# Length of the PE keep-busy matmul run between the first value projection and the first probability transposes

A Trainium2 kernel in raw Bass, reviewed for correctness before it was run.

## The reference

~~~python
import numpy as np
import jax
import jax.numpy as jnp
def _softmax(x, axis=-1):
    return jax.nn.softmax(x, axis=axis)
def _gelu(x):
    return jax.nn.gelu(x, approximate=True)
def _silu(x):
    return jax.nn.silu(x)
def _sigmoid(x):
    return jax.nn.sigmoid(x)
def _layernorm(x, axis=-1, eps=1e-05):
    m = jnp.mean(x, axis=axis, keepdims=True)
    v = jnp.var(x, axis=axis, keepdims=True)
    return (x - m) / jnp.sqrt(v + eps)
def _scatter_add(tgt, idx, src, axis=0):
    return tgt.at[idx].add(src)
def _segment_sum(src, seg, n):
    return jax.ops.segment_sum(src, seg, n)
kernel_name = 'mk_flamingo_gated_d1_seqx_r8_055a3b'
def setup_inputs(seed: int=0):
    np.random.seed(seed)
    _w = jnp.asarray
    def _rec_inputs():
        import jax
        import jax.numpy as jnp
        _rk = jax.random.key(seed)
        x = -4.161e-06 + 1 * jax.random.normal(jax.random.fold_in(_rk, 1), (4, 256, 256), jnp.float32)
        _lenS = 256 - jax.random.randint(jax.random.fold_in(_rk, 7), (4,), 0, max(1, 256 // 4) + 1, jnp.int32)
        _lenS2 = 256 - jax.random.randint(jax.random.fold_in(_rk, 8), (4,), 0, max(1, 256 // 4) + 1, jnp.int32)
        _ctx_2048P = jax.random.normal(jax.random.fold_in(_rk, 11), (4, 16, 256), jnp.float32)
        _ctx_2048c = jax.random.dirichlet(jax.random.fold_in(_rk, 511), 0.3 * jnp.ones((16,), jnp.float32), (4, 256))
        _ctx_2048t = jnp.einsum('bsk,bkd->bsd', _ctx_2048c, _ctx_2048P)
        _ctx_2048t = _ctx_2048t * jax.lax.rsqrt(jnp.mean(jnp.square(_ctx_2048t)) + 1e-12) * 0.953939
        ctx_2048 = -0.000192764 + 0.999654 * (_ctx_2048t + 0.3 * jax.random.normal(jax.random.fold_in(_rk, 611), (4, 256, 256), jnp.float32))
        _g = jax.random.normal(jax.random.fold_in(_rk, 9001), (2, 1), jnp.float32)
        _g = jnp.sign(_g) * jnp.maximum(jnp.abs(_g), 1.0) + (_g == 0) * 1.0
        g_xattn = _g[0]
        g_ffn = _g[1]
        return (x, ctx_2048, g_xattn, g_ffn)
    x, ctx_2048, g_xattn, g_ffn = _rec_inputs()
    def _L0_xattn_setup():
        import jax, jax.numpy as jnp
        import numpy as np
        FP8_MAX = 448.0
        EPS = 1e-05
        def _fp8_roundtrip(x):
            return x.astype(jnp.float8_e4m3fn).astype(jnp.float32)
        def _div_clamp_fp8(x, scale):
            y = jnp.clip(x.astype(jnp.float32) / scale, -FP8_MAX, FP8_MAX)
            y = y.astype(jnp.bfloat16).astype(jnp.float32)
            return _fp8_roundtrip(y)
        def _ln(x, w, b):
            mu = jnp.mean(x, axis=-1, keepdims=True)
            var = jnp.mean(jnp.square(x - mu), axis=-1, keepdims=True)
            return (x - mu) * jax.lax.rsqrt(var + EPS) * w + b
        def _fp8_linear_pertensor(x, wq, w_scale, in_scale):
            xq = _div_clamp_fp8(x, in_scale)
            return jnp.einsum('bsi,oi->bso', xq * in_scale, wq) * w_scale
        def _gqa(q, k, v):
            scale = 1.0 / np.sqrt(q.shape[-1])
            scores = jnp.einsum('bsghd,btgd->bghst', q, k) * scale
            p = jax.nn.softmax(scores, axis=-1)
            return jnp.einsum('bghst,btgd->bsghd', p, v)
        key = jax.random.key(seed)
        ks = jax.random.split(key, 8)
        B, S, SC, H, NH, G, D = (2, 256, 64, 256, 16, 8, 128)
        def qw(k, out_f, in_f):
            w = jax.random.normal(k, (out_f, in_f), jnp.float32) * 0.02
            sc = jnp.max(jnp.abs(w)) / FP8_MAX
            return (_fp8_roundtrip(w / sc), sc.astype(jnp.float32))
        wq, wq_s = qw(ks[0], NH * D, H)
        wqx, wqx_s = qw(ks[1], NH * D, H)
        wk, wk_s = qw(ks[2], G * D, H)
        wv, wv_s = qw(ks[3], G * D, H)
        wproj, wp_s = qw(ks[4], H, 2 * NH * D)
        return {'hidden_states': jax.random.normal(ks[5], (B, S, H), jnp.float32), 'cond': jax.random.normal(ks[6], (B, SC, H), jnp.float32), 'ln_w': jnp.ones((H,), jnp.float32), 'ln_b': jnp.zeros((H,), jnp.float32), 'wq': wq, 'wq_scale': wq_s, 'q_in_scale': jnp.full((H,), 0.05, jnp.float32), 'wqx': wqx, 'wqx_scale': wqx_s, 'qx_in_scale': jnp.full((H,), 0.05, jnp.float32), 'wk': wk, 'wk_scale': wk_s, 'k_in_scale': jnp.full((H,), 0.05, jnp.float32), 'wv': wv, 'wv_scale': wv_s, 'v_in_scale': jnp.full((H,), 0.05, jnp.float32), 'w_kv_x': jax.random.normal(ks[7], (2 * G * D, H), jnp.float32) * 0.02, 'qln_w': jnp.ones((D,), jnp.float32), 'qln_b': jnp.zeros((D,), jnp.float32), 'kln_w': jnp.ones((D,), jnp.float32), 'kln_b': jnp.zeros((D,), jnp.float32), 'qxln_w': jnp.ones((D,), jnp.float32), 'qxln_b': jnp.zeros((D,), jnp.float32), 'kxln_w': jnp.ones((D,), jnp.float32), 'kxln_b': jnp.zeros((D,), jnp.float32), 'wproj': wproj, 'proj_w_scale': wp_s, 'proj_in_scale': jnp.asarray(0.05, jnp.float32), 'proj_smooth': jnp.full((2 * NH * D,), 0.05, jnp.float32)}
    _L0_xattn_all = _L0_xattn_setup()
    _L0_xattn_in = {k: v for k, v in _L0_xattn_all.items() if k in ('ln_w', 'ln_b', 'wq', 'wq_scale', 'q_in_scale', 'wqx', 'wqx_scale', 'qx_in_scale', 'wk', 'wk_scale', 'k_in_scale', 'wv', 'wv_scale', 'v_in_scale', 'w_kv_x', 'qln_w', 'qln_b', 'kln_w', 'kln_b', 'qxln_w', 'qxln_b', 'kxln_w', 'kxln_b', 'wproj', 'proj_w_scale', 'proj_in_scale', 'proj_smooth')}
    del _L0_xattn_all
    def _L0_ffn_setup():
        import jax, jax.numpy as jnp
        import numpy as np
        E, TOPK, H, I = (8, 2, 256, 512)
        SOFTCAP = 30.0
        key = jax.random.key(seed)
        ks = jax.random.split(key, 5)
        s = 1.0 / np.sqrt(H)
        si = 1.0 / np.sqrt(I)
        return {'hidden_states': jax.random.normal(ks[0], (4, 256, H), jnp.float32), 'w_gate': jax.random.normal(ks[1], (H, E), jnp.float32) * s, 'w1': jax.random.normal(ks[2], (E, H, I), jnp.float32) * s, 'w3': jax.random.normal(ks[3], (E, H, I), jnp.float32) * s, 'w2': jax.random.normal(ks[4], (E, I, H), jnp.float32) * si}
    _L0_ffn_all = _L0_ffn_setup()
    _L0_ffn_in = {k: v for k, v in _L0_ffn_all.items() if k in ('w_gate', 'w1', 'w3', 'w2')}
    del _L0_ffn_all
    return {'x': x, 'ctx_2048': ctx_2048, 'g_xattn': g_xattn, 'g_ffn': g_ffn, 'L0_xattn_ln_w': _L0_xattn_in['ln_w'], 'L0_xattn_ln_b': _L0_xattn_in['ln_b'], 'L0_xattn_wq': _L0_xattn_in['wq'], 'L0_xattn_wq_scale': _L0_xattn_in['wq_scale'], 'L0_xattn_q_in_scale': _L0_xattn_in['q_in_scale'], 'L0_xattn_wqx': _L0_xattn_in['wqx'], 'L0_xattn_wqx_scale': _L0_xattn_in['wqx_scale'], 'L0_xattn_qx_in_scale': _L0_xattn_in['qx_in_scale'], 'L0_xattn_wk': _L0_xattn_in['wk'], 'L0_xattn_wk_scale': _L0_xattn_in['wk_scale'], 'L0_xattn_k_in_scale': _L0_xattn_in['k_in_scale'], 'L0_xattn_wv': _L0_xattn_in['wv'], 'L0_xattn_wv_scale': _L0_xattn_in['wv_scale'], 'L0_xattn_v_in_scale': _L0_xattn_in['v_in_scale'], 'L0_xattn_w_kv_x': _L0_xattn_in['w_kv_x'], 'L0_xattn_qln_w': _L0_xattn_in['qln_w'], 'L0_xattn_qln_b': _L0_xattn_in['qln_b'], 'L0_xattn_kln_w': _L0_xattn_in['kln_w'], 'L0_xattn_kln_b': _L0_xattn_in['kln_b'], 'L0_xattn_qxln_w': _L0_xattn_in['qxln_w'], 'L0_xattn_qxln_b': _L0_xattn_in['qxln_b'], 'L0_xattn_kxln_w': _L0_xattn_in['kxln_w'], 'L0_xattn_kxln_b': _L0_xattn_in['kxln_b'], 'L0_xattn_wproj': _L0_xattn_in['wproj'], 'L0_xattn_proj_w_scale': _L0_xattn_in['proj_w_scale'], 'L0_xattn_proj_in_scale': _L0_xattn_in['proj_in_scale'], 'L0_xattn_proj_smooth': _L0_xattn_in['proj_smooth'], 'L0_ffn_w_gate': _L0_ffn_in['w_gate'], 'L0_ffn_w1': _L0_ffn_in['w1'], 'L0_ffn_w3': _L0_ffn_in['w3'], 'L0_ffn_w2': _L0_ffn_in['w2']}
def reference(x, ctx_2048, g_xattn, g_ffn, L0_xattn_ln_w, L0_xattn_ln_b, L0_xattn_wq, L0_xattn_wq_scale, L0_xattn_q_in_scale, L0_xattn_wqx, L0_xattn_wqx_scale, L0_xattn_qx_in_scale, L0_xattn_wk, L0_xattn_wk_scale, L0_xattn_k_in_scale, L0_xattn_wv, L0_xattn_wv_scale, L0_xattn_v_in_scale, L0_xattn_w_kv_x, L0_xattn_qln_w, L0_xattn_qln_b, L0_xattn_kln_w, L0_xattn_kln_b, L0_xattn_qxln_w, L0_xattn_qxln_b, L0_xattn_kxln_w, L0_xattn_kxln_b, L0_xattn_wproj, L0_xattn_proj_w_scale, L0_xattn_proj_in_scale, L0_xattn_proj_smooth, L0_ffn_w_gate, L0_ffn_w1, L0_ffn_w3, L0_ffn_w2):
    import jax
    import jax.numpy as jnp
    def _L0_xattn_ref(hidden_states, cond, ln_w, ln_b, wq, wq_scale, q_in_scale, wqx, wqx_scale, qx_in_scale, wk, wk_scale, k_in_scale, wv, wv_scale, v_in_scale, w_kv_x, qln_w, qln_b, kln_w, kln_b, qxln_w, qxln_b, kxln_w, kxln_b, wproj, proj_w_scale, proj_in_scale, proj_smooth):
        import jax, jax.numpy as jnp
        import numpy as np
        FP8_MAX = 448.0
        EPS = 1e-05
        def _fp8_roundtrip(x):
            return x.astype(jnp.float8_e4m3fn).astype(jnp.float32)
        def _div_clamp_fp8(x, scale):
            y = jnp.clip(x.astype(jnp.float32) / scale, -FP8_MAX, FP8_MAX)
            y = y.astype(jnp.bfloat16).astype(jnp.float32)
            return _fp8_roundtrip(y)
        def _ln(x, w, b):
            mu = jnp.mean(x, axis=-1, keepdims=True)
            var = jnp.mean(jnp.square(x - mu), axis=-1, keepdims=True)
            return (x - mu) * jax.lax.rsqrt(var + EPS) * w + b
        def _fp8_linear_pertensor(x, wq, w_scale, in_scale):
            xq = _div_clamp_fp8(x, in_scale)
            return jnp.einsum('bsi,oi->bso', xq * in_scale, wq) * w_scale
        def _gqa(q, k, v):
            scale = 1.0 / np.sqrt(q.shape[-1])
            scores = jnp.einsum('bsghd,btgd->bghst', q, k) * scale
            p = jax.nn.softmax(scores, axis=-1)
            return jnp.einsum('bghst,btgd->bsghd', p, v)
        b, s, _ = hidden_states.shape
        sc = cond.shape[1]
        d = qln_w.shape[0]
        nh = wq.shape[0] // d
        g = wk.shape[0] // d
        hpg = nh // g
        ln_out = _ln(hidden_states, ln_w, ln_b)
        q = _fp8_linear_pertensor(ln_out, wq, wq_scale, q_in_scale).reshape(b, s, g, hpg, d)
        q = _ln(q, qln_w, qln_b)
        k = _fp8_linear_pertensor(ln_out, wk, wk_scale, k_in_scale).reshape(b, s, g, d)
        k = _ln(k, kln_w, kln_b)
        v = _fp8_linear_pertensor(ln_out, wv, wv_scale, v_in_scale).reshape(b, s, g, d)
        core = _gqa(q, k, v).reshape(b, s, nh * d)
        qx = _fp8_linear_pertensor(ln_out, wqx, wqx_scale, qx_in_scale).reshape(b, s, g, hpg, d)
        qx = _ln(qx, qxln_w, qxln_b)
        kvx = jnp.einsum('bsi,oi->bso', cond, w_kv_x)
        kx, vx = jnp.split(kvx, 2, axis=-1)
        kx = _ln(kx.reshape(b, sc, g, d), kxln_w, kxln_b)
        vx = vx.reshape(b, sc, g, d)
        xout = _gqa(qx, kx, vx).reshape(b, s, nh * d)
        cat = jnp.concatenate([core, xout], axis=-1)
        catq = _div_clamp_fp8(cat, proj_smooth)
        return jnp.einsum('bsi,oi->bso', catq, wproj) * (proj_in_scale * proj_w_scale)
    def _L0_ffn_ref(hidden_states, w_gate, w1, w3, w2):
        import jax, jax.numpy as jnp
        import numpy as np
        E, TOPK, H, I = (8, 2, 256, 512)
        SOFTCAP = 30.0
        orig_shape = hidden_states.shape
        x = hidden_states.reshape(-1, H)
        logits = x @ w_gate
        logits = SOFTCAP * jnp.tanh(logits / SOFTCAP)
        probs = jax.nn.softmax(logits, axis=-1)
        _, idx = jax.lax.top_k(probs, TOPK)
        mask = jax.nn.one_hot(idx, E, dtype=probs.dtype).sum(-2)
        weights = probs * mask
        out = jnp.zeros_like(x)
        for e in range(E):
            h = jax.nn.silu(x @ w1[e]) * (x @ w3[e])
            out = out + h @ w2[e] * weights[:, e:e + 1]
        return out.reshape(orig_shape)
    x = x + jnp.tanh(g_xattn[0]) * _L0_xattn_ref(_layernorm(x, axis=-1), ctx_2048, L0_xattn_ln_w, L0_xattn_ln_b, L0_xattn_wq, L0_xattn_wq_scale, L0_xattn_q_in_scale, L0_xattn_wqx, L0_xattn_wqx_scale, L0_xattn_qx_in_scale, L0_xattn_wk, L0_xattn_wk_scale, L0_xattn_k_in_scale, L0_xattn_wv, L0_xattn_wv_scale, L0_xattn_v_in_scale, L0_xattn_w_kv_x, L0_xattn_qln_w, L0_xattn_qln_b, L0_xattn_kln_w, L0_xattn_kln_b, L0_xattn_qxln_w, L0_xattn_qxln_b, L0_xattn_kxln_w, L0_xattn_kxln_b, L0_xattn_wproj, L0_xattn_proj_w_scale, L0_xattn_proj_in_scale, L0_xattn_proj_smooth)
    x = x + jnp.tanh(g_ffn[0]) * _L0_ffn_ref(_layernorm(x, axis=-1), L0_ffn_w_gate, L0_ffn_w1, L0_ffn_w3, L0_ffn_w2)
    return x
_drawn_inputs = setup_inputs
def setup_inputs(seed=0):
    import zlib
    import numpy as np
    out = dict(_drawn_inputs(seed))
    spreads = {'L0_xattn_ln_w': (1.0, 0.6),
     'L0_xattn_ln_b': (0.0, 0.1),
     'L0_xattn_q_in_scale': (0.05000000074505806, 0.6),
     'L0_xattn_qx_in_scale': (0.05000000074505806, 0.6),
     'L0_xattn_k_in_scale': (0.05000000074505806, 0.6),
     'L0_xattn_v_in_scale': (0.05000000074505806, 0.6),
     'L0_xattn_qln_w': (1.0, 0.6),
     'L0_xattn_qln_b': (0.0, 0.8),
     'L0_xattn_kln_w': (1.0, 0.6),
     'L0_xattn_kln_b': (0.0, 0.8),
     'L0_xattn_qxln_w': (1.0, 0.6),
     'L0_xattn_qxln_b': (0.0, 0.773),
     'L0_xattn_kxln_w': (1.0, 0.6),
     'L0_xattn_kxln_b': (0.0, 0.8),
     'L0_xattn_proj_smooth': (0.05000000074505806, 0.2)}
    factors = {}
    for name, (base, spread) in spreads.items():
        noise = np.random.default_rng([zlib.crc32(name.encode()), seed]).standard_normal(out[name].shape)
        drawn = base * np.exp(spread * noise) if base else spread * noise
        out[name] = jnp.asarray(drawn.astype(out[name].dtype))
    for name, factor in factors.items():
        out[name] = (out[name] * factor).astype(out[name].dtype)
    return out
~~~

## The kernel before

This version passed the check below.

Parts that the change does not touch are left out, as marked.

~~~python
from collections import namedtuple
from contextlib import ExitStack
import concourse.bass as bass
from concourse import mybir
P = 128
F32, F32R = mybir.dt.float32, mybir.dt.float32r
BF16, F16, I16 = mybir.dt.bfloat16, mybir.dt.float16, mybir.dt.int16
ALU = mybir.AluOpType
ACT = mybir.ActivationFunctionType
AX = mybir.AxisListType.X
EPS = 1e-5
FP8_MAX = 448.0
GRID = 2.0 ** -8
CLIP = FP8_MAX * GRID
ROUND7 = 1.5 * 2.0 ** 23 * 2.0 ** 7
ROWS = 1.5 * 2.0 ** 23 * P
C_LNW, C_LNB, C_INS, C_HLN, C_SMOOTH, C_SCAL = 0, 2, 4, 12, 20, 52
N_COLS = 60
S_WQ, S_WQX, S_WK, S_WV, S_PROJ, S_PIN, S_GX, S_GF = range(8)
CAP = 30.0
TOP = 2
EARLY, EARLY_AT = 1184, 33416
Route = namedtuple("Route", "gate_w table ones before bias cap top top_i top_f pick chosen gap fgate bank "
                            "row_cleared e_loaded gw_loaded hat_stored sums_begun tables_cast f_gated gap_ready ranked places_set")
def attention(nc, x, ctxT, wT, wkvT, wpT, cols, eye, w_gate, tables, firsts, acc, attn_gate, ident, col, half, spare, row_norm,
              route, x_hat, out, expert_w, early, w1, w3, w2):
    B, S, H = x.shape
    T = B * S
    NT = T // P
    KT = H // P
    ST = S // P
    D = P
    G = 8
    BLK = 8 * D
    NC_C = 6
    HC = 2 * S
    es = ExitStack()
    with es:
        def sb(name, shape, dt=F32):
            return es.enter_context(nc.sbuf_tensor(name, shape, dt))
        def sem(name):
            return es.enter_context(nc.semaphore(name))
        def bank(name):
            return es.enter_context(nc.psum_tensor(name, [P, 512], F32))
# ... lines 45 to 59 left out
        QN = 2 * ST * NC_C * D
# ... lines 61 to 98 left out
        t_bank = [bank("t_0"), route.bank]
        o_bank, acc_bank = bank("o_bank"), bank("acc_bank")
        cols_loaded = sem("cols_loaded")
        x_loaded = [sem(f"x_loaded_{c}") for c in range(3)]
# ... lines 103 to 136 left out
        U = B * G
        CENTRED = (NC_C + 1, NC_C - 1)
        SCALES = ((0, 1, 2, 3, 4, 4, 5, None), (0, 1, 2, 3, 5, None, 7, 7))
        pt_bank, hd_bank = t_bank
        E = route.gate_w.shape[2]
        T_LANE, T_PLACE, T_BEFORE = firsts[0], firsts[4], firsts[-1]
        xnT = [start[:, b * KT * S:(b + 1) * KT * S].rearrange("p (k t) -> p k t", k=KT) for b in range(B)]
        HATS = [range(2 * b, 2 * b + 2) for b in range(B - 1)] + [range(NT - 2, NT - 1), range(NT - 1, NT)]
        RANKED = (range(0, NT - 2 * ST), range(NT - 2 * ST, NT - ST), range(NT - ST, NT))
        early_banks = ((pj_a, pj_b), s_bank, (o_bank, acc_bank), (pj_a, pj_b))
        chunks = ((0, 2), (2, 4), (4, 8))
        homes = (start[:, 0:4 * HC // 2], start[:, QN // 2:QN // 2 + 4 * HC // 2])
# ... lines 149 to 204 left out
            def load_wp(g):
                for a in range(2):
                    sp.dma_start(wp_raw[:, 2 * a:2 * a + 2, :],
                                 wp_v[:, g * 2 + a * 2 * G:g * 2 + a * 2 * G + 2, :]).then_inc(wp_loaded, 16)
            def load_x(c):
                t = slice(*chunks[c])
                sp.dma_start(acc[:, t], x.rearrange("b (s p) h -> p (b s) h", p=P)[:, t]).then_inc(x_loaded[c], 16)
            def load_ctx(c):
                t = slice(chunks[c][0] * P, chunks[c][1] * P)
                sp.dma_start(ctx_raw[:, :, t], ctxT.rearrange("(k p) t -> p k t", p=P)[:, :, t]).then_inc(ctx_loaded[c], 16)
            load_x(0)
            sp.dma_start(col[:], cols).then_inc(cols_loaded, 16)
            sp.dma_start(ident[:], eye).then_inc(cols_loaded, 16)
            load_x(1)
            load_w(0)
            load_ctx(0)
            load_ctx(1)
            load_x(2)
            sp.dma_start(v0_raw, wq_v[:, :, 5 * G * D:5 * G * D + D]).then_inc(v0_loaded, 16)
            load_ctx(2)
            load_wp(0)
            for g in range(1, G):
                sp.wait_ge(w_ready, g)
                load_w(g)
                sp.wait_ge(wp_ready, g)
                load_wp(g)
            sp.dma_start(route.gate_w[:], w_gate.rearrange("(k p) e -> p k e", p=P)).then_inc(route.gw_loaded, 16)
            sp.dma_start(route.table[:], tables).then_inc(route.gw_loaded, 16)
            sp.wait_ge(w_ready, G)
            sp.dma_start(x1, x.rearrange("b (s p) h -> p (b s) h", p=P)).then_inc(x_reloaded, 16)
            def load_expert(e, some=(0, 1, 2)):
                n = KT * w1.shape[2]
                at = expert_w[:, 3 * e * n:3 * (e + 1) * n]
                for i in some:
                    w = (w1, w3, w2)[i]
                    rows = w.shape[1] // P
                    sp.dma_start(at[:, i * n:(i + 1) * n].rearrange("p (k c) -> p k c", k=rows),
                                 w[e].rearrange("(k p) c -> p k c", p=P)).then_inc(route.e_loaded, 16)
            sp.wait_ge(pj_done, 4 * U)
            for e in range(E - 1):
                load_expert(e)
            sp.wait_ge(acc_read, 4 * (G - 1))
            load_expert(E - 1, (0, 1))
            sp.wait_ge(tile_out, ST)
            load_expert(E - 1, (2,))
            sp.wait_ge(row_norm, NT)
            hat_rows = x_hat.rearrange("(t p) h -> p t h", p=P)
            sp.dma_start(hat_rows[:, 0:NT], acc[:]).then_inc(route.hat_stored, 16)
            sp.wait_ge(route.row_cleared, 1)
            sp.dma_start(hat_rows[:, NT, :], no_row).then_inc(route.hat_stored, 16)
            sp.dma_start(out.rearrange("b (s p) h -> p (b s) h", p=P), x1).then_inc(route.sums_begun, 16)
        @block.tensor
        def _(pe):
            def project_q(v, par, b, st, to=pj_a, free=None):
                n = 2 * v + st if free is None else free
                t0 = (b * ST + st) * P
                if above(n, 0):
                    pe.wait_ge(normq_done, n)
                for typ, c0 in ((0, 0), (1, 2 * D)):
                    for i, (k, part) in enumerate(((0, 0), (0, 1), (1, 0), (1, 1))):
                        m = pe.matmul(to[:, c0:c0 + 2 * D], xq[:, typ, k, t0:t0 + P],
                                      w_ring[:, par, part, k, c0:c0 + 2 * D], start=i == 0, stop=i == 3)
                m.then_inc(pj_done, 1)
            def project_kv(v, par, b, st, to=pj_b, free=None):
                n = 2 * v + st if free is None else free
                t0 = (b * ST + st) * P
                if above(n, 0):
                    pe.wait_ge(normkv_done, n)
                even, o0, o1, n = pair_of(v)
                for i, (k, part) in enumerate(((0, 0), (0, 1), (1, 0), (1, 1))):
                    pe.matmul(to[:, o0:o0 + n], xq[:, 2 if even else 3, k, t0:t0 + P],
                              w_ring[:, par, part, k, 4 * D + o0:4 * D + o0 + n], start=i == 0, stop=i == 3)
                trio = [(k, c, part) for k in range(KT) for c, part in ((ctx_hi, 0), (ctx_hi, 1), (ctx_lo, 0))]
                for i, (k, c, part) in enumerate(trio):
                    m = pe.matmul(to[:, o1:o1 + 2 * D], c[:, k, t0:t0 + P], w_ring[:, par, part, k, 4 * D + o1:6 * D + o1],
                                  start=i == 0, stop=i == len(trio) - 1)
                m.then_inc(pj_done, 1)
            def project_v0(to, half):
                for j in range(B):
                    t0 = (B * half + j) * P
                    for i, (k, part) in enumerate(((0, 0), (0, 1), (1, 0), (1, 1))):
                        m = pe.matmul(to[:, j * D:(j + 1) * D], xq[:, 3, k, t0:t0 + P], v0_w[:, part, k, :], start=i == 0, stop=i == 3)
                m.then_inc(v0_done, 1)
            def scores(u, b, a, st):
                f = 4 * u + 2 * a + st
                if st == 0 and a == 0:
                    pe.wait_ge(ksplit_done, u + 1)
                    pe.wait_ge(qsplit_done, u + 1)
                if st == 0 and a == 1:
                    pe.wait_ge(xsplit_done, u + 1)
                if above(f, 1):
                    pe.wait_ge(exp_done, f - 1)
                if f == B + 1:
                    pe.wait_ge(v0_split, 2)
                kc = home_of(b, 1) + a * S
                for h in range(2):
                    qc = home_of(b, 2 * a) + h * S + st * P
                    for i, (l, r) in enumerate(((qk_hi, qk_hi), (qk_hi, qk_lo), (qk_lo, qk_hi))):
                        m = pe.matmul(s_bank[st][:, h * S:(h + 1) * S], l[:, qc:qc + P], r[:, kc:kc + S], start=i == 0, stop=i == 2)
                m.then_inc(scores_done, 1)
            def turn_probs(u, a, st):
                f = 4 * u + 2 * a + st
                pe.wait_ge(probs_ready, f + 1)
                two = isinstance(u, int) and f > 4 * (U - 2)
                if above(f, 0):
                    pe.wait_ge(ptlo_done, f - 1 if two else f)
                if two and st == 1:
                    pe.wait_ge(normq_done, 2 * U)
                to = turned(u, a, st)
                for kt in range(ST):
                    for h in range(2):
                        c = (kt * 2 + h) * P
                        m = pe.transpose(to[:, c:c + P], probs[:, st, h * S + kt * P:h * S + (kt + 1) * P], ident[:])
                m.then_inc(pt_done, 1)
            def turn_heads(u, b, i, to=hd_bank):
                if i < 2:
                    pe.wait_ge((normq_done, normkv_done)[i], 2 * u + 2)
                if u > 0:
                    pe.wait_ge(aff_done, 3 * u + i)
                for j, blk in enumerate(((0, 1), (4, 5), (2, 3))[i]):
                    for st in range(ST):
                        c = (j * ST + st) * P
                        ahead = blk == 4 and u // B % 2 == 1
                        n = k_next[:, b, st, :] if ahead else qn[:, b % 2, st, blk * D:(blk + 1) * D]
                        m = pe.transpose(to[:, c:c + P], n, ident[:])
                m.then_inc(tq_done, 1)
            def values(u, b, a):
                pe.wait_ge(ptlo_done, 4 * u + 2 * a + 2)
                if above(2 * u + a, 0):
                    pe.wait_ge(o_read, 2 * u + a)
                vc = 0 if a else (2 if u // B % 2 == 0 else 1) * D
                trio = [(kt, l, r) for kt in range(ST) for l, r in ((v_hi, pt_hi), (v_lo, pt_hi), (v_hi, pt_lo))]
                for i, (kt, l, r) in enumerate(trio):
                    m = pe.matmul(o_bank[:], l[:, b, kt, vc:vc + D],
                                  r[:, 2 * kt:2 * kt + 2, :].rearrange("p h s -> p (h s)"),
                                  start=i == 0, stop=i == len(trio) - 1)
                m.then_inc(pv_done, 1)
            def out_project(g, par, b, u, st, to=None):
                last = to is not None
                if not last:
                    to = acc_bank[:, st * H:(st + 1) * H]
                if st == 0:
                    pe.wait_ge(cq_done, 2 * u + 2)
                    if b == 0:
                        pe.wait_ge(wp_ready, g + 1)
                    if above(u, 0) and not last:
                        pe.wait_ge(acc_read, u)
                n = 0
                for a in range(2):
                    for h in range(2):
                        for part in range(2):
                            m = pe.matmul(to,
                                          cq[:, b % 2, a, h * S + st * P:h * S + (st + 1) * P],
                                          wp_ring[:, par, part, 2 * a + h, :], start=n == 0, stop=n == 7)
                            n += 1
                if last:
                    m.then_inc(tile_out, 1)
                elif st == ST - 1:
                    m.then_inc(out_done, 1)
            def turn_input(c):
                pe.wait_ge(z_ready, c + 1)
                if c == 2:
                    pe.wait_ge(xq_y, 16)
                for k in range(KT):
                    for j, t in enumerate(range(*chunks[c])):
                        to = t_bank[c][:, (k * 2 + j) * P:(k * 2 + j + 1) * P] if c < 2 else t_bank[k][:, j * P:(j + 1) * P]
                        m = pe.transpose(to, acc[:, t, k * P:(k + 1) * P], ident[:])
                m.then_inc(zt_done, 1)
            def stay_awake(to, times):
                for _ in range(times):
                    pe.matmul(to[:, 0:P], ident[:], ident[:], start=True, stop=True)
            pe.wait_ge(cols_loaded, 32)
            turn_input(0)
            turn_input(1)
            pe.wait_ge(xq_ready, 4)
            pe.wait_ge(w_ready, 1)
            for n in range(2):
                project_q(0, 0, 0, n, early_banks[n][0], 0)
                if n == 0:
                    pe.wait_ge(ctx_split, 1)
                project_kv(0, 0, 0, n, early_banks[n][1], 0)
            pe.wait_ge(xq_ready, 8)
            pe.wait_ge(ctx_split, 2)
            project_q(1, 0, 1, 0, o_bank, 0)
            project_kv(1, 0, 1, 0, acc_bank, 0)
            turn_input(2)
            pe.wait_ge(normq_done, 1)
            stay_awake(pj_a, 11)
            turn_heads(0, 0, 0, s_bank[0])
            turn_heads(0, 0, 1, s_bank[1])
            turn_heads(0, 0, 2, pj_b)
            project_q(1, 0, 1, 1, pj_a, 1)
            scores(0, 0, 0, 0)
            scores(0, 0, 0, 1)
            pe.wait_ge(aff_done, 3)
            project_kv(1, 0, 1, 1, pj_b, 1)
            pe.wait_ge(xq_y, 20)
            pe.wait_ge(v0_ready, 1)
            project_v0(pt_bank, 0)
            pe.wait_ge(normq_done, 3)
            stay_awake(o_bank, 6)
            pe.wait_ge(v0_split, 1)
            turn_probs(0, 0, 0)
            scores(0, 0, 1, 0)
            scores(0, 0, 1, 1)
            stay_awake(o_bank, 4)
            turn_probs(0, 0, 1)
            pe.wait_ge(xq_ready, 16)
            pe.wait_ge(ctx_split, 3)
            project_q(2, 0, 2, 0, o_bank, 3)
            project_kv(2, 0, 2, 0, acc_bank, 3)
            turn_heads(1, 1, 0)
            pe.wait_ge(exp_done, 4)
            project_v0(s_bank[1], 1)
            turn_heads(1, 1, 1)
            project_q(2, 0, 2, 1, pj_a, 4)
            project_kv(2, 0, 2, 1, pj_b, 4)
            pe.wait_ge(normq_done, 5)
            values(0, 0, 0)
            turn_heads(1, 1, 2)
            def step(g, par, b):
                u = 4 * g + b
                gv, pv, bv = later(g, par, b, 2)
                bh = later(g, par, b, 1)[2]
                g1, p1, b1 = later(g, par, b, -1)
                g2, p2, b2 = later(g, par, b, -2)
                if above(u, 0):
                    turn_probs(u - 1, 1, 0)
                scores(u, b, 0, 0)
                scores(u, b, 0, 1)
                if below(u + 1):
                    turn_heads(u + 1, bh, 0)
                if below(u + 2):
                    if bv == 0:
                        pe.wait_ge(w_ready, gv + 1)
                    project_q(u + 2, pv, bv, 0)
                if above(u, 0):
                    turn_probs(u - 1, 1, 1)
                if below(u + 2):
                    project_kv(u + 2, pv, bv, 0)
                if above(u, 1):
                    out_project(g2, p2, b2, u - 2, 1)
                if below(u + 1):
                    turn_heads(u + 1, bh, 1)
                if above(u, 0):
                    values(u - 1, b1, 1)
                turn_probs(u, 0, 0)
                scores(u, b, 1, 0)
                scores(u, b, 1, 1)
                if below(u + 2):
                    project_q(u + 2, pv, bv, 1)
                turn_probs(u, 0, 1)
                if below(u + 1):
                    turn_heads(u + 1, bh, 2)
                if below(u + 2):
                    project_kv(u + 2, pv, bv, 1)
                values(u, b, 0)
                if above(u, 0):
                    out_project(g1, p1, b1, u - 1, 0)
            def turn_hat(n):
                to = (pj_a, pj_b)[n % 2]
                pe.wait_ge(row_norm, HATS[n][-1] + 1)
                if n == 0:
                    pe.wait_ge(ptlo_done, 4 * U)
                if n >= 2:
                    pe.wait_ge(xnt_ready, n - 1)
                w = len(HATS[n]) * P
                for k in range(KT):
                    for i, t in enumerate(HATS[n]):
                        m = pe.transpose(to[:, k * w + i * P:k * w + (i + 1) * P], acc[:, t, k * P:(k + 1) * P], ident[:])
                m.then_inc(xnt_turned, 1)
            def logits(n):
                pe.wait_ge(xnt_ready, n + 1)
                if n == 0:
                    pe.wait_ge(route.gw_loaded, 32)
                if n == 2:
                    pe.wait_ge(acc_read, U - 1)
                if n == 3:
                    pe.wait_ge(capped, 1)
                to = acc_bank if n == 2 else pt_bank
                for t in HATS[n]:
                    st = t % ST
                    for k in range(KT):
                        m = pe.matmul(to[:, t * E:(t + 1) * E], xnT[t // ST][:, k, st * P:(st + 1) * P], route.gate_w[:, k, :],
                                      start=k == 0, stop=k == KT - 1)
                m.then_inc(logits_done, 1)
            def rank(part):
                pe.wait_ge(chosen_ready, part + 1)
                if part == 0:
                    pe.wait_ge(route.tables_cast, 3)
                    pe.wait_ge(aff_done, 3 * U)
                if part == 1:
                    pe.wait_ge(place_chain, 1)
                if part == 2:
                    pe.wait_ge(chosen_summed, 1)
                for t in RANKED[part]:
                    to = route.bank[:, (NT + t) * E:(NT + t + 1) * E]
                    for i, v in enumerate(chosen_ahead(t)):
                        pe.matmul(to, route.ones[:], v, start=i == 0, stop=False)
                    m = pe.matmul(to, route.before[:], route.chosen[:, t, :], start=t == 0, stop=True)
                m.then_inc(counted, 1)
            def chosen_ahead(t):
                first = RANKED[2][0]
                if t < first:
                    return [route.chosen[:, i, :] for i in range(t)]
                return [chosen_sum[:]] + [route.chosen[:, i, :] for i in range(first, t)]
            steps(step)
            scores(29, 1, 0, 0)
            turn_probs(28, 1, 0)
            out_project(G - 2, 0, 3, 27, 1)
            scores(29, 1, 0, 1)
            turn_heads(30, 2, 0)
            turn_probs(28, 1, 1)
            project_q(31, 1, 3, 0)
            project_kv(31, 1, 3, 0)
            scores(29, 1, 1, 0)
            turn_probs(29, 0, 0)
            values(28, 0, 1)
            turn_heads(30, 2, 1)
            scores(29, 1, 1, 1)
            project_q(31, 1, 3, 1)
            turn_probs(29, 0, 1)
            turn_heads(30, 2, 2)
            project_kv(31, 1, 3, 1)
            scores(30, 2, 0, 0)
            values(29, 1, 0)
            turn_probs(29, 1, 0)
            out_project(G - 1, 1, 0, 28, 0)
            out_project(G - 1, 1, 0, 28, 1)
            turn_probs(29, 1, 1)
            turn_heads(31, 3, 0)
            scores(30, 2, 0, 1)
            scores(30, 2, 1, 0)
            turn_heads(31, 3, 1)
            values(29, 1, 1)
            turn_probs(30, 0, 0)
            turn_heads(31, 3, 2)
            turn_probs(30, 0, 1)
            scores(30, 2, 1, 1)
            turn_probs(30, 1, 0)
            values(30, 2, 0)
            scores(31, 3, 0, 0)
            scores(31, 3, 0, 1)
            turn_probs(30, 1, 1)
            out_project(G - 1, 1, 1, 29, 0)
            out_project(G - 1, 1, 1, 29, 1)
            scores(31, 3, 1, 0)
            values(30, 2, 1)
            turn_probs(31, 0, 0)
            scores(31, 3, 1, 1)
            turn_probs(31, 0, 1)
            values(31, 3, 0)
            turn_probs(31, 1, 0)
            out_project(G - 1, 1, 2, 30, 0)
            turn_probs(31, 1, 1)
            out_project(G - 1, 1, 2, 30, 1)
            values(31, 3, 1)
            turn_hat(0)
            turn_hat(1)
            logits(0)
            logits(1)
            out_project(G - 1, 1, 3, 31, 0, s_bank[0][:, 0:H])
            out_project(G - 1, 1, 3, 31, 1, s_bank[1][:, 0:H])
            turn_hat(2)
            rank(0)
            logits(2)
            turn_hat(3)
            turn_hat(4)
            logits(3)
            logits(4)
            rank(1)
            rank(2)
            for i, v in enumerate(chosen_ahead(NT)):
                pe.matmul(route.bank[:, 2 * NT * E:(2 * NT + 1) * E], route.ones[:], v, start=i == 0, stop=False)
            pe.matmul(route.bank[:, 2 * NT * E:(2 * NT + 1) * E], route.ones[:], route.bias[:],
                      start=False, stop=True).then_inc(route.ranked, 1)
        @block.scalar
        def _(act):
            def square_q(v, st, src=pj_a):
                act.wait_ge(pj_done, 2 * (2 * v + st) + 1)
                for j in range(4):
                    act.activation(sq_junk[:, j, :], src[:, j * D:(j + 1) * D], ACT.Square, scale=float(D) ** -0.5,
                                   accum_out=ssq[:, st, j:j + 1])
            def square_kv(v, b, st, src=pj_b):
                act.wait_ge(pj_done, 2 * (2 * v + st) + 2)
                even, _, _, n = pair_of(v)
                for j in range(3 if even else 1):
                    act.activation(sq_junk[:, 4 + j, :], src[:, j * D:(j + 1) * D], ACT.Square, scale=float(D) ** -0.5,
                                   accum_out=ssq[:, st, 4 + j:5 + j])
                if st == 0 and above(v, B - 1):
                    act.wait_ge(pv_done, 2 * v - 2 * B + 2)
                first, vs = (3 * D, D) if even else (D, D + n)
                act.copy(v_hi[:, b, st, 0:vs], src[:, first:first + vs]).then_inc(stats_ready, 1)
            def copy_v0(half, src):
                act.wait_ge(v0_done, half + 1)
                act.copy(v_hi[:, 2 * half:2 * half + 2, :, 2 * D:3 * D],
                         src[:].rearrange("p (b s d) -> p b s d", b=2, s=ST)).then_inc(v0_copied, 1)
            def exps(u, a, st):
                f = 4 * u + 2 * a + st
                act.wait_ge(max_done, f + 1)
                if above(f, 1):
# ... lines 606 to 623 left out
            def smooth(g, u, a):
# ... lines 625 to 632 left out
                for h in range(2):
                    m = act.activation(y_bf[:, a, h * S:(h + 1) * S], o_bank[:, h * S:(h + 1) * S], ACT.Copy,
                                       scale=inv_smooth[:, bass.ds(g * 2 + a * 16 + h, 1)])
                m.then_inc(o_read, 1)
# ... lines 637 to 712 left out
            exps(0, 1, 1)
            square_q(2, 0, o_bank)
            square_kv(2, 2, 0, acc_bank)
            affine(1, 0)
# ... lines 717 to 821 left out
        def _(dve):
# ... lines 823 to 1058 left out
            weights_lo(1, 1, 3)
            normalise_q(2, 2, 0, o_bank)
            normalise_kv(2, 2, 0, acc_bank)
            split_heads(1, 1, 0)
# ... lines 1063 to 1427 left out
def experts(nc, expert_w, early, firsts, out, acc, ident, route, x_hat, SLOTS, inner):
    NT, H = acc.shape[1:]
    E = route.gate_w.shape[2]
    KT = H // P
    I = inner
    IT = I // P
    es = ExitStack()
    with es:
        def sb(name, shape, dt=F32):
            return es.enter_context(nc.sbuf_tensor(name, shape, dt))
        def sem(name):
            return es.enter_context(nc.semaphore(name))
        def bank(name):
            return es.enter_context(nc.psum_tensor(name, [P, 512], F32))
# ... lines 1442 to 1515 left out
        QUARTER = TOP * NT // 4
# ... lines 1517 to 1532 left out
        def _(pe):
# ... lines 1534 to 1587 left out
            def find_fill():
# ... lines 1589 to 1592 left out
                m.then_inc(fill_found, 1)
            def stay_awake(times):
                for _ in range(times):
                    pe.matmul(h3_bank[1][:, 0:P], ident[:], acc[:, 0, 0:P], start=True, stop=True)
            stay_awake(10)
            pe.wait_ge(slots_known, 1)
            turn_rows(0, 0)
            stay_awake(2)
            hidden(0, 0, 0)
            rank_last()
# ... lines 1603 to 1858 left out
def block_kernel(nc, x, ctxT, wT, wkvT, wpT, cols, eye, w_gate, w1, w3, w2, tables, out):
    B, S, H = x.shape
    slots = slot_count(B * S, w1.shape[0])
    x_hat = nc.dram_tensor("x_hat", [B * S + P, H], F32).ap()
    T, E = B * S // P, w1.shape[0]
    firsts = table_columns(E, slots, TOP * T)
    es = ExitStack()
    with es:
        def sb(name, shape, dt=F32):
            return es.enter_context(nc.sbuf_tensor(name, shape, dt))
# ... lines 1869 to 1874 left out
        row_norm = es.enter_context(nc.semaphore("row_norm"))
        route = Route(
# ... lines 1877 to 1880 left out
            bank=es.enter_context(nc.psum_tensor("route_bank", [P, 512], F32)),
            **{n: es.enter_context(nc.semaphore(n)) for n in ("row_cleared", "e_loaded", "gw_loaded", "hat_stored", "sums_begun", "tables_cast", "f_gated",
                                                              "gap_ready", "ranked", "places_set")})
        home = [P, E * 3 * (H // P) * w1.shape[2]]
        with nc.sbuf_tensor("expert_w", home, F32) as expert_w:
            with nc.sbuf_tensor("early_gap", [P, EARLY_AT - home[1]], F32):
                with nc.sbuf_tensor("early", [P, EARLY], F32) as early:
# ... lines 1888 to 1897 left out
def tables(np, tokens, experts):
    middle = np.arange(P) - (P - 1) / 2.0
    earlier = np.tril(np.ones((experts, experts), np.float32), -1)
    flat = [np.arange(experts), earlier.ravel(), np.arange(slot_count(tokens, experts)) * P,
            np.tile(np.arange(0, tokens, P), 2) - tokens, middle]
    same = np.tile(np.concatenate(flat).astype(np.float32), (P, 1))
    return np.concatenate([same, middle.astype(np.float32)[:, None], np.triu(np.ones((P, P), np.float32), 1)], axis=1)
def kernel(**inputs):
# ... lines 1906 to 1936 left out
    args = [nc.dram_tensor(k, v.shape, mybir.dt.from_np(v.dtype), kind="ExternalInput").ap() for k, v in arrays.items()]
    out = nc.dram_tensor("out", i["x"].shape, F32, kind="ExternalOutput").ap()
# ... lines 1939 to 1942 left out
~~~

## The change

The tensor engine runs throwaway identity matmuls while it waits on the other engines, so that its clock stays ungated during the attention start-up. This version shortens one such run on `o_bank` from six matmuls to five, so that the filler fits the idle time better and the probability transposes that follow can issue sooner. No real work, buffer or semaphore is meant to change.

~~~diff
--- before.py
+++ after.py
@@ -401,9 +401,9 @@
             pe.wait_ge(xq_y, 20)
             pe.wait_ge(v0_ready, 1)
             project_v0(pt_bank, 0)
             pe.wait_ge(normq_done, 3)
-            stay_awake(o_bank, 6)
+            stay_awake(o_bank, 5)
             pe.wait_ge(v0_split, 1)
             turn_probs(0, 0, 0)
             scores(0, 0, 1, 0)
             scores(0, 0, 1, 1)
~~~

## The check

The check is the build for the chip, then a run in the instruction-level simulator with its race detector on. The run must end, and the outputs must be finite and agree with the reference within bounds. The ways it can end:

A. it passes
B. a data race: two accesses to the same memory (SBUF, PSUM or DRAM) that nothing orders, a PSUM bank conflict among them
C. a semaphore race: a wait that different increments can meet, or an increment or clear that is not ordered with a wait and can change what the wait sees
D. deadlock or hang: instructions wait on each other for ever, whether the build finds the cycle, the simulator stops, or the run times out
E. NaN or inf turns up in an output or on the way
F. wrong values: finite, but they differ from the reference by more than the check allows
G. a read of memory that was never written or still holds another tile's data, or an access out of bounds
H. the build refuses the kernel: no space, an operand or instruction that the hardware rules do not allow, or a check of the builder such as low-precision accumulation
I. the chip stops the program with an error

## The review, before the run

The edit removes one iteration of `pe.matmul(to[:, 0:P], ident[:], ident[:], start=True, stop=True)`. That instruction carries no `then_inc`, reads only `ident` and writes only `o_bank[:, 0:128]`. Three things could depend on the count: a semaphore, the contents of `o_bank`, or an order that only elapsed time provided.

**Semaphores.** No increment is lost. PE's `pj_done` sequence is still 1 to 4 for unit 0, 5 and 6 for unit 1 half 0, 7 and 8 for unit 1 half 1, then 9 and 10 for `project_q(2, 0, 2, 0, o_bank, 3)` and its kv partner. `square_q(2, 0, o_bank)` waits for 2·(2·2+0)+1 = 9, which matches. `v0_done`, `pt_done`, `scores_done` and `tq_done` sit on real work and are untouched. No wait is added or removed, so no cycle can appear.

**`o_bank` before the run.** Its last real content is `project_q(1, 0, 1, 0, o_bank, 0)`, read by ScalarE's squares and VectorE's normalise. `pe.wait_ge(normq_done, 3)` stands directly before the filler. The third normalise is unit 1 half 0, and the real reuse of the bank also waits for 3 through `free=3`. The normalise needs the sums of squares, so the ScalarE read should be covered too. The guard protects five writes exactly as it protected six.

**`o_bank` after the run.** `stay_awake(o_bank, 4)` overwrites the same columns. `project_q(2, …, o_bank, 3)` then fills all 512 columns in two groups, each with `start=i == 0`. `values(0, 0, 0)` comes only after `pe.wait_ge(normq_done, 5)`, the normalise of unit 2 half 0. Nobody reads the filler's result.

**Written bits.** The Trainium skill's PSUM page says a first matmul clears the bits of its own bank over the written quadrants only. Every filler matmul is a complete group in `o_bank`, and no accumulation is open there. One fewer leaves the same state.

**Work that now starts sooner.**
- `turn_probs(0, 0, 0)` follows `pe.wait_ge(v0_split, 1)` and waits `probs_ready` ≥ 1. The first covers the reuse of the transpose bank after `project_v0(pt_bank, 0)`, and the second covers its input.
- `scores(0, 0, 1, 0)` has f = 2 and waits `exp_done` ≥ 1 and `xsplit_done` ≥ 1. `scores(0, 0, 1, 1)` has f = 3 and waits `exp_done` ≥ 2.
- `turn_probs(0, 0, 1)` waits `probs_ready` ≥ 2 and `ptlo_done` ≥ 1.
- `project_q(2, …)` follows `xq_ready` ≥ 16 and `ctx_split` ≥ 3.

None of these relies on the filler's duration.

**Other reads.** `ident` is loaded before PE's first transpose, under `pe.wait_ge(cols_loaded, 32)`. Shapes, dtypes, allocations and numerics are unchanged. The other `stay_awake` in `experts` is a separate function on `h3_bank[1]`.

**Least trust.** The weakest place is the timing shift of one 128-column matmul. On a chip it could expose an unordered pair in the omitted ScalarE or VectorE code, for example the readers of `pt_bank` behind `v0_split`. The visible waits are absolute counts on the needed events, and the six-matmul version passed with the same ordering graph. The clock gate described on the TensorE page affects speed only.

Chances: A 0.95, B 0.015, C 0.012, D 0.006, E 0.002, F 0.006, G 0.004, H 0.003, I 0.002.

Forecast: A

## The result

The version passed the check. It also gave the right result on a Trainium2 chip.

## An earlier try

An earlier version of this change failed with a data race:

~~~text
PsumBankConflict: PSUM bank conflict (core 0): Activation READ(route_bank) and the earlier PE WRITE(route_bank) both use PSUM bank 0, partitions 0-31, and nothing orders them: the earlier instruction is PE instruction #147 and engine Activation is only synchronized with PE instructions through #139. Two engines may not access one 2048-byte PSUM bank within the same 32-partition quadrant at the same time, reads included and whether or not their bytes overlap (here partitions 0-127 on PE and 0-127 on Activation): the bank is one single-ported RAM per partition and the hardware does not arbitrate. On trn2 the NEFF runs to completion and NRT reports TRAINIUM_NC_ERROR_TYPE_PSUM_COLLISION (NRT_EXEC_COMPLETED_WITH_ERR, code 1004), a colliding read can return corrupted data and a colliding Activation or DVE write is mostly dropped; measured for every pairing of a PE write, an Activation read or write and a DVE read or write in one block, clean across quadrants and across banks. Order the two with a semaphore wait, or put them on different banks. (neuron-cc's scheduler fences such pairs, in a pass concourse does not run; Tile serializes the accesses to each PSUM bank.)
[cut]
~~~

From that version to this one:

~~~diff
--- before.py
+++ after.py
@@ -395,24 +395,25 @@
             turn_heads(0, 0, 2, pj_b)
             project_q(1, 0, 1, 1, pj_a, 1)
             scores(0, 0, 0, 0)
             scores(0, 0, 0, 1)
             pe.wait_ge(aff_done, 3)
             project_kv(1, 0, 1, 1, pj_b, 1)
             pe.wait_ge(xq_y, 20)
             pe.wait_ge(v0_ready, 1)
             project_v0(pt_bank, 0)
-            stay_awake(hd_bank, 8)
+            pe.wait_ge(normq_done, 3)
+            stay_awake(o_bank, 5)
             pe.wait_ge(v0_split, 1)
             turn_probs(0, 0, 0)
             scores(0, 0, 1, 0)
             scores(0, 0, 1, 1)
-            stay_awake(hd_bank, 4)
+            stay_awake(o_bank, 4)
             turn_probs(0, 0, 1)
             pe.wait_ge(xq_ready, 16)
             pe.wait_ge(ctx_split, 3)
             project_q(2, 0, 2, 0, o_bank, 3)
             project_kv(2, 0, 2, 0, acc_bank, 3)
             turn_heads(1, 1, 0)
             pe.wait_ge(exp_done, 4)
             project_v0(s_bank[1], 1)
             turn_heads(1, 1, 1)
~~~

## Why

The edit removes one filler matmul. The filler carries no `then_inc`, so every semaphore count is as in the six-matmul version, which passed. What must hold is that filler may run in `o_bank` at this point.

**Bank free before the filler.** The last real content of `o_bank` is `project_q(1, 0, 1, 0, o_bank, 0)`. `pe.wait_ge(normq_done, 3)` stands directly before `stay_awake(o_bank, 5)`. The kernel uses the same threshold for the next real write: `project_q(2, 0, 2, 0, o_bank, 3)` passes `free=3`, and `project_q` turns that into `pe.wait_ge(normq_done, n)`. Without the wait, no printed line would keep PE from writing while the bank is still being read. That variant was not run.

**Filler before the next reader.** Both runs into `o_bank`, of five and of four matmuls, precede `project_q(2, …)` in PE order. `square_q(2, 0, o_bank)` waits for 2·(2·2+0)+1 = 9 on `pj_done`, and that projection raises it to 9. The projection rewrites all 512 columns, so the filler's product reaches nobody.

**What the earlier try shows.** It had `stay_awake(hd_bank, 8)` at this place and failed with `Activation READ(route_bank) and the earlier PE WRITE(route_bank)`. `hd_bank` is `t_bank[1]`, which is `route.bank`.

Matmuls and transposes on PE, counted from 1, locate the write:
- the three `turn_input` calls give 4, 4 and 8, which is 16;
- the three early project pairs give 3·18 = 54, total 70;
- `stay_awake(pj_a, 11)` reaches 81, and three `turn_heads` of 4 reach 93;
- `project_q` reaches 101, two `scores` of 6 reach 113, and `project_kv` reaches 123;
- `project_v0(pt_bank, 0)` adds 16 and ends at 139; the eight fillers are 140 to 147.

If the tool counts the same way, #139 is the matmul that raises `v0_done`, which `copy_v0` waits for, and #147 is the last filler. No increment follows #139 before the fillers end.

The read is most likely of the k = 1 half of `turn_input(2)`, which goes to `t_bank[k]` and so to `hd_bank`. PE's wait `xq_y` ≥ 20 before `project_v0(pt_bank, 0)` would then cover only the `pt_bank` half. `pe.wait_ge(xq_ready, 16)`, ahead of the next printed write known to go to `hd_bank`, in `turn_heads(1, 1, 0)`, stands after both fillers (the target of `turn_probs` comes from `turned`, which is left out). The fillers would also have overwritten columns 0 to 127 of data still to be read. This is an inference, because the reading lines are left out.

Moving both runs to `o_bank` removes that pair. The wait on `normq_done` gives the new bank its own guard.

**Work that now starts sooner.** `turn_probs(0, 0, 0)` still follows `v0_split` ≥ 1 and `probs_ready` ≥ 1. The two `scores` after it wait for `exp_done` ≥ 1 and ≥ 2. These are counts of events and do not depend on how long the filler lasts.

**Not settled.** The bank and the wait changed together, so no run shows `o_bank` without the wait. That `normq_done` ≥ 3 also covers ScalarE's reads of `o_bank` rests on lines left out. No timing of five against six is shown.

## On a chip

The version also gave the right result on a Trainium2 chip, so for that run nothing remains open. In general a bank collision depends on when two engines meet: the Trainium skill's page "PSUM — Partial Sum Buffer" says the hardware does not arbitrate, and that colliding reads can return wrong data near the edge of the overlap even without an error. The ordering by waits in the code, more than one clean run, is what carries over to other timings.

## The review in hindsight

The forecast was right. The deciding step was to match the guard of the filler to the guard of the next real write: `pe.wait_ge(normq_done, 3)` "stands directly before the filler", and the real reuse "also waits for 3 through `free=3`". Together with the missing `then_inc`, that reduces the edit to a shift in time.

The review then went through the next pieces of work that start sooner on PE and found a count on an event in each case. As far as the printed lines go, that left no way for a shorter filler to matter there.

Its place of least trust was the timing shift, with the readers of `pt_bank` behind `v0_split` as the example. The earlier try shows that a sensitive choice in this stretch was the bank the filler writes: `hd_bank` still had a ScalarE reader there. The review did check the chosen bank, so this is no flaw in the argument. The coverage of ScalarE's read of `o_bank` was stated as likely ("should be covered too"), which is as far as the lines printed allow.

## What to carry to other kernels

A filler matmul whose result nobody reads is still a PSUM write: before placing one, find the last access to its bank by every other engine and the wait that covers that access. One check is to compare with the waits that stand ahead of the next real write to the same bank: each earlier access to the bank by another engine that they cover must be covered before the filler too. Before changing only the count of such filler, check that it carries no increment, that no accumulation is open in its bank, and that what follows it waits on events rather than on elapsed time.
